# A change to a kernel

A Trainium2 kernel in Tile for eight cores. Each change is traced through the code before it is run; then its result is given, and at the end why.

## The inputs

From the reference program:

~~~python
kernel_name = 'mk_flamingo_gated_d1_seqx_r8_82ab09'
~~~

The reference program's inputs, by name, type and shape, before any split over the cores:

~~~text
x: bfloat16 [8, 128, 256]
ctx_2048: bfloat16 [8, 128, 256]
g_xattn: bfloat16 [1]
g_ffn: bfloat16 [1]
L0_xattn_Wq: bfloat16 [128, 128]
L0_xattn_bq: bfloat16 [128]
L0_xattn_Wk: bfloat16 [128, 128]
L0_xattn_bk: bfloat16 [128]
L0_xattn_Wv: bfloat16 [128, 128]
L0_xattn_bv: bfloat16 [128]
L0_xattn_Wo: bfloat16 [128, 128]
L0_xattn_bo: bfloat16 [128]
L0_ffn_w_router: bfloat16 [256, 32]
L0_ffn_corr_bias: bfloat16 [32]
L0_ffn_gate_w: bfloat16 [32, 256, 176]
L0_ffn_up_w: bfloat16 [32, 256, 176]
L0_ffn_down_w: bfloat16 [32, 176, 256]
L0_ffn_sh_gate_w: bfloat16 [256, 352]
L0_ffn_sh_up_w: bfloat16 [256, 352]
L0_ffn_sh_down_w: bfloat16 [352, 256]
~~~

## The kernel

This version passes the check below.

~~~python
import numpy as np
from concourse import bass, mybir
from concourse.libnrt import (
    PhysicalAddress,
    get_dma_mask_from_physical,
    logical_to_physical_core_id,
)
from concourse.masks import make_identity
BF = mybir.dt.bfloat16
F32 = mybir.dt.float32
F16 = mybir.dt.float16
I32 = mybir.dt.int32
ACT = mybir.ActivationFunctionType
ALU = mybir.AluOpType
AX = mybir.AxisListType
ET = mybir.EngineType
PE, POOL = ET.PE, ET.Pool
B, C, T = 8, 128, 256
NH, KC = 16, 8
SCALE = 1.0 / np.sqrt(KC)
E, M = 32, 176
NG, EG = 4, 8
NJ = EG * M // 128
EPS = 1e-5
def input_shard_spec():
    core = ("core_a", "core_b", "hbm")
    return {"x": (core, None, None), "ctx_2048": (core, None, None)}
def softmax_true_max(tc, nc, rot, psb, ident, hbf, q, kk, va, o_f):
    with tc.For_i(0, NH) as h:
        qm = rot.tile([128, T], F16, name="qm")
        nc.vector.tensor_scalar(
            out=qm[:], in0=q[:], scalar1=hbf[:, bass.ds(h, 1)], scalar2=None, op0=ALU.mult
        )
        for tt in range(2):
            f_ps = psb.tile([128, T], F32, name="f_ps", tag="b")
            nc.tensor.matmul(f_ps[:], qm[:, tt * 128 : (tt + 1) * 128], kk[:], start=True, stop=True)
            nm = rot.tile([128, 1], F32, name="nm")
            nc.vector.reduce_max(out=nm[:], in_=f_ps[:], axis=AX.X)
            nc.vector.tensor_scalar(out=nm[:], in0=nm[:], scalar1=-float(SCALE), scalar2=None, op0=ALU.mult)
            fp = rot.tile([128, T], BF, name="fp")
            nc.scalar.activation(fp[:], f_ps[:], ACT.Exp, scale=float(SCALE), bias=nm[:])
            ft_ps = psb.tile([128, 2, 128], BF, name="ft_ps", tag="b")
            ft = rot.tile([128, 2, 128], BF, name="ft")
            for s in range(2):
                nc.tensor.transpose(ft_ps[:, s, :], fp[:, s * 128 : (s + 1) * 128], ident[:])
            nc.vector.tensor_copy(out=ft[:], in_=ft_ps[:])
            vh = rot.tile([128, 2, KC + 1], F16, name="vh")
            nc.vector.tensor_copy(out=vh[:, :, None, :], in_=va[:, :, bass.ds(h, 1), :])
            po = psb.tile([128, KC + 1], F32, name="po", tag="b")
            for s in range(2):
                nc.tensor.matmul(po[:], ft[:, s, :], vh[:, s, :], start=(s == 0), stop=(s == 1))
            nc.vector.tensor_copy(out=o_f[:, tt, bass.ds(h, 1), :], in_=po[:, None, :])
def kernel(tc, ins, outs):
    nc = tc.nc
    out = outs[0]
    A = "L0_xattn_"
    F = "L0_ffn_"
    with (
        nc.allow_non_contiguous_dma("bias columns"),
        tc.sbuf_pool(name="const", bufs=1) as const,
        tc.sbuf_pool(name="wts", bufs=1) as wts,
        tc.sbuf_pool(name="work", bufs=1) as work,
        tc.sbuf_pool(name="rot", bufs=6) as rot,
        tc.psum_pool(name="psb", bufs=5) as psb,
        tc.psum_pool(name="psm", bufs=1) as psm,
        tc.psum_pool(name="psx", bufs=1) as psx,
        tc.manual_schedule(engines={ET.PE, ET.Activation, ET.DVE, ET.Pool, ET.SP}),
    ):
        x_sb = work.tile([128, T], BF, name="x_sb")
        c_sb = work.tile([128, T], BF, name="c_sb")
        w4 = work.tile([128, 4, 128], BF, name="w4")
        bcol = work.tile([128, 4], BF, name="bcol")
        bk_b = work.tile([128, 1], BF, name="bk_b")
        bq_b = work.tile([128, 1], BF, name="bq_b")
        nc.scalar.preload_act_table_set("natural_log_exp_and_others")
        gts = work.tile([128, 2], BF, name="gts")
        cb_b = work.tile([128, E], BF, name="cb_b")
        wr_b = work.tile([128, 2, E], BF, name="wr_b")
        shg = wts.tile([128, 2, 352], BF, name="shg")
        shu = wts.tile([128, 2, 352], BF, name="shu")
        shd = wts.tile([128, 3, 256], BF, name="shd")
        gs_, us_, gw, uw, dw = [], [], [], [], []
        for g in range(NG):
            gs_.append(wts.tile([128, EG, 2, M], BF, name=f"gs{g}"))
            us_.append(wts.tile([128, EG, 2, M], BF, name=f"us{g}"))
            gw.append(wts.tile([128, 2, EG, M], BF, name=f"gw{g}"))
            uw.append(wts.tile([128, 2, EG, M], BF, name=f"uw{g}"))
            dw.append(wts.tile([128, NJ, 256], BF, name=f"dw{g}"))
        def load_gu(stage, g, nm):
            es = slice(g * EG, (g + 1) * EG)
            nc.sync.dma_start(out=stage[g][:], in_=ins[F + nm][es].rearrange("e (p k) m -> p e k m", k=2))
        def load_d(g):
            es = slice(g * EG, (g + 1) * EG)
            nc.sync.dma_start(
                out=dw[g][:],
                in_=ins[F + "down_w"][es].rearrange("e m h -> (e m) h").rearrange("(p j) h -> p j h", j=NJ),
            )
        nc.sync.dma_start(out=x_sb[:], in_=ins["x"][0])
        nc.sync.dma_start(out=w4[:, 0, :], in_=ins[A + "Wk"][:, :])
        nc.sync.dma_start(out=w4[:, 1, :], in_=ins[A + "Wq"][:, :])
        nc.sync.dma_start(out=c_sb[:], in_=ins["ctx_2048"][0])
        nc.sync.dma_start(out=w4[:, 2, :], in_=ins[A + "Wv"][:, :])
        load_gu(gs_, 0, "gate_w")
        nc.sync.dma_start(out=w4[:, 3, :], in_=ins[A + "Wo"][:, :])
        nc.sync.dma_start(out=wr_b[:], in_=ins[F + "w_router"].rearrange("(k p) e -> p k e", k=2))
        nc.sync.dma_start(out=cb_b[:], in_=ins[F + "corr_bias"][None, :].to_broadcast((128, E)))
        nc.sync.dma_start(out=bcol[:, 2:3], in_=ins[A + "bv"][:, None])
        nc.sync.dma_start(out=bcol[:, 3:4], in_=ins[A + "bo"][:, None])
        load_gu(us_, 0, "up_w")
        nc.sync.dma_start(out=shg[:], in_=ins[F + "sh_gate_w"].rearrange("(p k) m -> p k m", k=2))
        nc.sync.dma_start(out=shu[:], in_=ins[F + "sh_up_w"].rearrange("(p k) m -> p k m", k=2))
        nc.sync.dma_start(
            out=shd[:, 0:2, :], in_=ins[F + "sh_down_w"][0:256].rearrange("(a p) h -> p a h", a=2)
        )
        nc.sync.dma_start(out=shd[:96, 2, :], in_=ins[F + "sh_down_w"][256:352])
        for g in range(1, NG):
            load_gu(gs_, g, "gate_w")
            load_gu(us_, g, "up_w")
            load_d(g - 1)
        load_d(NG - 1)
        nc.gpsimd.dma_start(out=bk_b[:], in_=ins[A + "bk"][:, None])
        ident = const.tile([128, 128], BF, name="ident")
        make_identity(nc, ident[:])
        nc.gpsimd.dma_start(out=bq_b[:], in_=ins[A + "bq"][:, None])
        nc.gpsimd.dma_start(out=gts[:, 0:1], in_=ins["g_xattn"][None, :].to_broadcast((128, 1)))
        nc.gpsimd.dma_start(out=gts[:, 1:2], in_=ins["g_ffn"][None, :].to_broadcast((128, 1)))
        every = work.tile([128, B, T], BF, name="every")
        nc.gpsimd.memset(every[:], 0.0)
        for g in range(NG):
            nc.gpsimd.tensor_copy(out=gw[g][:].rearrange("p k e m -> p e k m"), in_=gs_[g][:])
            nc.gpsimd.tensor_copy(out=uw[g][:].rearrange("p k e m -> p e k m"), in_=us_[g][:])
        eps_c = const.tile([128, 1], F32, name="eps_c")
        nc.vector.memset(eps_c[:], EPS)
        ones = const.tile([128, 128], BF, name="ones")
        nc.vector.memset(ones[:], 1.0)
        va = work.tile([128, 2, NH, KC + 1], F16, name="va")
        nc.vector.memset(va[:], 1.0)
        safe = work.tile([NH, 2], BF, name="safe")
        nc.vector.memset(safe[:], 1.0)
        def ln_scale(st, nm):
            mv = work.tile([128, 2], F32, name=nm + "mv")
            rs = work.tile([128, 1], F32, name=nm + "rs")
            nc.vector.bn_aggr(out=mv[:], in_=st)
            nc.scalar.activation(rs[:], mv[:, 1:2], ACT.Ln, bias=eps_c[:])
            nc.scalar.activation(rs[:], rs[:], ACT.Exp, scale=-0.5)
            return mv, rs
        mask1 = const.tile([128, 4], F32, name="mask1")
        nc.vector.reduce_sum(
            out=mask1[:], in_=ident[:].rearrange("p (i j r) -> p j i r", i=4, j=4, r=8), axis=AX.XY
        )
        st1 = work.tile([128, 6], F32, name="st1")
        nc.vector.bn_stats(out=st1[:], in_=x_sb[:])
        mv1, rs1 = ln_scale(st1[:], "l1")
        mask = const.tile([128, 4, 128], F16, name="mask")
        nc.vector.tensor_copy(out=mask[:], in_=mask1[:, :, None].to_broadcast((128, 4, 128)))
        wT = work.tile([128, 4, 128], BF, name="wT")
        def w_transpose(i, pool, tag):
            w_ps = pool.tile([128, 128], BF, name="w_ps", tag=tag)
            nc.tensor.transpose(w_ps[:], w4[:, i, :], ident[:])
            nc.vector.tensor_copy(out=wT[:, i, :], in_=w_ps[:])
        H2 = [slice(0, 128), slice(128, 256)]
        w_transpose(0, psb, "b")
        bkq = work.tile([128, 2], F32, name="bkq")
        nc.vector.tensor_copy(out=bkq[:, 0:1], in_=bk_b[:])
        wq_ps = psb.tile([128, 128], BF, name="wq_ps", tag="b")
        nc.tensor.transpose(wq_ps[:], w4[:, 1, :], ident[:])
        nc.scalar.copy(out=wT[:, 1, :], in_=wq_ps[:])
        xn = work.tile([128, T], F16, name="xn")
        kk = work.tile([128, T], F16, name="kk")
        q = work.tile([128, T], F16, name="q")
        km = work.tile([128, 4, T], F16, name="km")
        k_ps = [psb.tile([128, 128], F32, name=f"k_ps{s}", tag="b") for s in range(2)]
        q_ps = [psb.tile([128, 128], F32, name=f"q_ps{s}", tag="b") for s in range(2)]
        for s in range(2):
            nc.tensor.matmul(k_ps[s][:], wT[:, 0, :], c_sb[:, H2[s]], start=True, stop=True)
        for s in range(2):
            nc.vector.tensor_scalar(
                out=xn[:, H2[s]], in0=x_sb[:, H2[s]], scalar1=mv1[:, 0:1], scalar2=rs1[:],
                op0=ALU.subtract, op1=ALU.mult,
            )
            if s == 0:
                nc.vector.tensor_copy(out=bkq[:, 1:2], in_=bq_b[:])
            nc.tensor.matmul(q_ps[s][:], wT[:, 1, :], xn[:, H2[s]], start=True, stop=True)
        for s in range(2):
            nc.scalar.activation(kk[:, H2[s]], k_ps[s][:], ACT.Identity, bias=bkq[:, 0:1])
            nc.scalar.activation(q[:, H2[s]], q_ps[s][:], ACT.Identity, bias=bkq[:, 1:2])
            nc.vector.tensor_tensor(
                out=km[:, :, H2[s]], in0=mask[:], in1=kk[:, None, H2[s]].to_broadcast((128, 4, 128)), op=ALU.mult
            )
        pT = work.tile([128, 2, 2, NH, 128], BF, name="pT")
        def qk(sc, tt, s, i, j):
            nc.tensor.matmul(
                sc[:, j, :], km[32 * i : 32 * i + 32, j, H2[s]], q[32 * i : 32 * i + 32, H2[tt]],
                start=True, stop=True,
            )
        def expo(sc, tt, s, i, j0=0, j1=4):
            nc.scalar.activation(
                pT[:, tt, s, 4 * i + j0 : 4 * i + j1, :], sc[:, j0:j1, :], ACT.Exp, scale=float(SCALE)
            )
        def scores(tt, s, i):
            sc = psb.tile([128, 4, 128], F32, name="sc", tag="b")
            for j in range(4):
                qk(sc, tt, s, i, j)
            expo(sc, tt, s, i)
        def pv(o_ps, tt, i):
            for h in range(4 * i, 4 * i + 4):
                for s in range(2):
                    nc.tensor.matmul(
                        o_ps[:, h, :], pT[:, tt, s, h, :], va[:, s, h, :], start=(s == 0), stop=(s == 1)
                    )
        for j0 in (0, 2):
            sc = psb.tile([128, 4, 128], F32, name="sc", tag="b")
            for j in (j0, j0 + 1):
                qk(sc, 0, 0, 0, j)
            expo(sc, 0, 0, 0, j0, j0 + 2)
        for i in range(1, 4):
            scores(0, 0, i)
        hb = const.tile([128, NH], BF, name="hb")
        nc.vector.reduce_max(out=hb[:], in_=ident[:].rearrange("p (h r) -> p h r", r=KC), axis=AX.X)
        hbf = const.tile([128, NH], F32, name="hbf")
        nc.vector.tensor_copy(out=hbf[:], in_=hb[:])
        identh = const.tile([128, 128], F16, name="identh")
        nc.vector.tensor_copy(out=identh[:], in_=ident[:])
        sq = work.tile([128, 2, T], BF, name="sq")
        nc.vector.tensor_tensor(out=sq[:, 0, :], in0=q[:], in1=q[:], op=ALU.mult)
        w_transpose(2, psb, "b")
        nc.vector.tensor_tensor(out=sq[:, 1, :], in0=kk[:], in1=kk[:], op=ALU.mult)
        scores(0, 1, 0)
        v_ps = psm.tile([128, 2, 128], F32, name="v_ps", tag="m")
        for s in range(2):
            nc.tensor.matmul(v_ps[:, s, :], c_sb[:, H2[s]], wT[:, 2, :], start=True, stop=True)
        for s in range(2):
            nc.vector.tensor_copy(out=va[:, s, :, 0:KC], in_=v_ps[:, s, :].rearrange("p (h k) -> p h k", h=NH))
        tg = const.tile([128, 2], F32, name="tg")
        for i in range(1, 4):
            scores(0, 1, i)
        nc.scalar.activation(tg[:], gts[:], ACT.Exp, scale=2.0)
        w_transpose(3, psb, "b")
        scores(1, 0, 0)
        x2_ps = [psx.tile([128, 128], F32, name="x2_ps0", tag="x0"), None]
        o_ps0 = psx.tile([128, NH, KC + 1], F32, name="o_ps0", tag="x1")
        st2 = work.tile([128, 2, 6], F32, name="st2")
        oT = [work.tile([128, 128], F16, name=f"oT{tt}") for tt in range(2)]
        o_sbs = [work.tile([128, NH, KC], F16, name=f"o_sb{tt}") for tt in range(2)]
        def residual(tt):
            nc.tensor.matmul(x2_ps[tt][:], ident[:], x_sb[:, H2[tt]], start=True, stop=False)
        def normalize(tt, o, pool, tag):
            rec = work.tile([128, NH], F32, name="rec")
            nc.vector.reciprocal(out=rec[:], in_=o[:, :, KC])
            o_sb = o_sbs[tt]
            nc.vector.scalar_tensor_tensor(
                out=o_sb[:], in0=o[:, :, 0:KC], scalar=tg[:, 0:1],
                in1=rec[:, :, None].to_broadcast((128, NH, KC)), op0=ALU.mult, op1=ALU.mult,
            )
            if tt == 1:
                bn2(0)
            oT_ps = pool.tile([128, 128], F16, name="oT_ps", tag=tag)
            nc.tensor.transpose(oT_ps[:], o_sb[:].rearrange("p h k -> p (h k)"), identh[:])
            nc.vector.tensor_copy(out=oT[tt][:], in_=oT_ps[:])
        def project(tt):
            nc.tensor.matmul(x2_ps[tt][:], wT[:, 3, :], oT[tt][:], start=False, stop=True)
        def bn2(tt):
            nc.vector.bn_stats(out=st2[:, tt, :], in_=x2_ps[tt][:])
        n_ps = psm.tile([NH, 2, T], F32, name="n_ps", tag="m")
        nc.tensor.matmul(n_ps[:], hb[:], sq[:], start=True, stop=True)
        nmax = work.tile([NH, 2], F32, name="nmax")
        nc.vector.reduce_max(out=nmax[:], in_=n_ps[:], axis=AX.X)
        nc.vector.tensor_scalar(
            out=safe[:, 0:1], in0=nmax[:, 0:1], scalar1=nmax[:, 1:2], scalar2=float((60.0 / SCALE) ** 2),
            op0=ALU.mult, op1=ALU.is_le,
        )
        scores(1, 0, 1)
        scores(1, 0, 2)
        nc.vector.tensor_scalar(out=tg[:], in0=tg[:], scalar1=1.0, scalar2=None, op0=ALU.add)
        nc.vector.reciprocal(out=tg[:], in_=tg[:])
        nc.vector.tensor_scalar(out=tg[:], in0=tg[:], scalar1=-2.0, scalar2=1.0, op0=ALU.mult, op1=ALU.add)
        for i in range(2):
            pv(o_ps0, 0, i)
        scores(1, 0, 3)
        scores(1, 1, 0)
        c_ps = psm.tile([1, 1], F32, name="c_ps", tag="m")
        nc.tensor.matmul(c_ps[:], safe[:, 0:1], safe[:, 1:2], start=True, stop=True)
        safe_i = work.tile([1, 1], I32, name="safe_i")
        nc.vector.tensor_copy(out=safe_i[:], in_=c_ps[:])
        scores(1, 1, 1)
        scores(1, 1, 2)
        for i in range(2, 4):
            pv(o_ps0, 0, i)
        scores(1, 1, 3)
        residual(0)
        o_ps1 = psm.tile([128, NH, KC + 1], F32, name="o_ps1", tag="m")
        pv(o_ps1, 1, 0)
        normalize(0, o_ps0[:], psb, "b")
        pv(o_ps1, 1, 1)
        cnt = nc.values_load(safe_i[0:1, 0:1], min_val=0, max_val=16)
        for i in range(2, 4):
            pv(o_ps1, 1, i)
        with tc.If(cnt < 16, preferred_fallthrough_block=False):
            o_f = work.tile([128, 2, NH, KC + 1], F32, name="o_f")
            softmax_true_max(tc, nc, rot, psb, ident, hbf, q, kk, va, o_f)
            nc.vector.tensor_copy(out=o_ps1[:], in_=o_f[:, 1])
            normalize(0, o_f[:, 0], psb, "b")
        project(0)
        x2_ps[1] = psx.tile([128, 128], F32, name="x2_ps1", tag="x1")
        residual(1)
        xr_ps = psb.tile([128, 2, 128], BF, name="xr_ps", tag="b")
        for tt in range(2):
            nc.tensor.transpose(xr_ps[:, tt, :], x_sb[:, H2[tt]], ident[:])
        xr = work.tile([128, 2, 128], BF, name="xr")
        nc.scalar.copy(out=xr[:], in_=xr_ps[:])
        cs_ps = psb.tile([128, E], F32, name="cs_ps", tag="b")
        for tt in range(2):
            nc.tensor.matmul(cs_ps[:], ones[:], wr_b[:, tt, :], start=(tt == 0), stop=(tt == 1))
        cs = work.tile([128, E], F32, name="cs")
        nc.scalar.copy(out=cs[:], in_=cs_ps[:])
        normalize(1, o_ps1[:], psb, "b")
        ow_ps = psb.tile([128, E], F32, name="ow_ps", tag="b")
        for tt in range(2):
            nc.tensor.matmul(
                ow_ps[:], o_sbs[tt][:].rearrange("p h k -> p (h k)"), wr_b[:, tt, :],
                start=(tt == 0), stop=(tt == 1),
            )
        ow = work.tile([128, E], F16, name="ow")
        nc.scalar.copy(out=ow[:], in_=ow_ps[:])
        project(1)
        bn2(1)
        def keep_busy(n, width):
            for _ in range(n):
                nc.tensor.matmul(
                    busy[:, :width], gw[0][:, 0].rearrange("p e m -> p (e m)")[:, 0:128],
                    gs_[0][:].rearrange("p e k m -> p (e k m)")[:, 0:width], start=True, stop=True,
                )
        busy = psb.tile([128, 512], F32, name="busy", tag="b")
        keep_busy(1, 512)
        lg_ps = psm.tile([128, E + 1], F32, name="lg_ps", tag="m")
        for tt in range(2):
            nc.tensor.matmul(lg_ps[:, 0:E], xr[:, tt, :], wr_b[:, tt, :], start=(tt == 0), stop=False)
        nc.tensor.matmul(lg_ps[:, 0:E], wT[:, 3, :], ow[:], start=False, stop=True)
        nc.tensor.matmul(lg_ps[:, E : E + 1], wT[:, 3, :], bcol[:, 2:3], start=True, stop=True)
        keep_busy(2, 512)
        keep_busy(1, 256)
        mv2, rs2 = ln_scale(st2[:], "l2")
        warm = work.tile([128, 1], F32, name="warm")
        nc.scalar.activation(warm[:], rs2[:], ACT.Silu)
        x2c = work.tile([128, T], F16, name="x2c")
        for tt in range(2):
            nc.vector.tensor_scalar(
                out=x2c[:, H2[tt]], in0=x2_ps[tt][:], scalar1=mv2[:, 0:1], scalar2=None, op0=ALU.subtract
            )
        diag = work.tile([128, 128], F16, name="diag")
        nc.vector.tensor_scalar(out=diag[:], in0=identh[:], scalar1=rs2[:], scalar2=None, op0=ALU.mult)
        nlg = work.tile([128, E], F32, name="nlg")
        nc.vector.scalar_tensor_tensor(
            out=nlg[:], in0=cs[:], scalar=mv2[:, 0:1], in1=lg_ps[:, 0:E], op0=ALU.mult, op1=ALU.subtract
        )
        nrs = work.tile([128, 1], F32, name="nrs")
        nc.vector.tensor_scalar(out=nrs[:], in0=rs2[:], scalar1=-0.5, scalar2=None, op0=ALU.mult)
        th = work.tile([128, E], F32, name="th")
        nc.scalar.activation(th[:], nlg[:], ACT.Tanh, scale=nrs[:])
        boe = work.tile([128, 1], F32, name="boe")
        nc.vector.tensor_scalar(out=boe[:], in0=lg_ps[:, E : E + 1], scalar1=bcol[:, 3:4], scalar2=None, op0=ALU.add)
        boe2 = work.tile([128, 1], F32, name="boe2")
        nc.vector.tensor_tensor(out=boe2[:], in0=boe[:], in1=tg[:, 0:1], op=ALU.mult)
        htg = const.tile([128, 1], F32, name="htg")
        nc.vector.tensor_scalar(out=htg[:], in0=tg[:, 1:2], scalar1=0.5, scalar2=None, op0=ALU.mult)
        cbp = work.tile([128, E], F32, name="cbp")
        nc.vector.tensor_scalar(out=cbp[:], in0=cb_b[:], scalar1=0.5, scalar2=None, op0=ALU.add)
        xT_ps = [psb.tile([128, 128], F32, name=f"xT_ps{k}", tag="b") for k in range(2)]
        xT = work.tile([128, 2, 128], F16, name="xT")
        for k in range(2):
            nc.tensor.matmul(
                xT_ps[k][:], x2c[:].rearrange("p (h k) -> p k h", k=2)[:, k, :], diag[:], start=True, stop=True
            )
        y_ps = [psx.tile([128, 128], F32, name=f"y_ps{tt}", tag=f"x{tt}") for tt in range(2)]
        for tt in range(2):
            nc.tensor.matmul(y_ps[tt][:], ident[:], x_sb[:, H2[tt]], start=True, stop=False)
            nc.tensor.matmul(y_ps[tt][:], wT[:, 3, :], oT[tt][:], start=False, stop=False)
        for k in range(2):
            nc.vector.tensor_copy(out=xT[:, k, :], in_=xT_ps[k][:])
        n_down = [0]
        total = 3 + NG * NJ
        def spans(n, widths):
            out_, a = [], 0
            while a < n:
                b = a
                while b < n and widths[b] == widths[a]:
                    b += 1
                out_.append((widths[a], slice(a, b)))
                a = b
            return out_
        def gu(js, widths, lhs_g, lhs_u, cbg=None, evac=False, scale=1.0):
            n = len(js)
            g_ps = psb.tile([128, 4, 128], F32, name="g_ps", tag="b")
            u_ps = psb.tile([128, 4, 128], F32, name="u_ps", tag="b")
            for ps_, lhs in ((g_ps, lhs_g), (u_ps, lhs_u)):
                for a, j in enumerate(js):
                    for k in range(2):
                        nc.tensor.matmul(
                            ps_[: widths[a], a, :], lhs(k, j), xT[:, k, :], start=(k == 0), stop=(k == 1)
                        )
            sg = rot.tile([128, 4, 128], BF, name="sg")
            hh = rot.tile([128, 4, 128], BF, name="hh")
            for w, sl in spans(n, widths):
                nc.scalar.activation(sg[:w, sl], g_ps[:w, sl], ACT.Silu)
            u = u_ps
            if evac:
                u = rot.tile([128, 4, 128], BF, name="u_sb")
                for w, sl in spans(n, widths):
                    nc.scalar.activation(
                        u[:w, sl], u_ps[:w, sl], ACT.Copy, scale=scale if isinstance(scale, float) else scale[:w]
                    )
            if cbg is not None:
                sc_ = rot.tile([128, 4, 128], BF, name="sc_")
                nc.vector.tensor_tensor(
                    out=sc_[:, :n], in0=sg[:, :n], in1=cbg[:, None, :].to_broadcast((128, n, 128)), op=ALU.mult
                )
                sg = sc_
            def mul():
                for w, sl in spans(n, widths):
                    nc.vector.tensor_tensor(out=hh[:w, sl], in0=u[:w, sl], in1=sg[:w, sl], op=ALU.mult)
                return hh
            return mul
        def comb_mul(hh, n, g):
            h2 = rot.tile([128, 4, 128], BF, name="h2")
            nc.vector.tensor_tensor(
                out=h2[:, :n], in0=hh[:, :n], in1=cb[:, g, None, :].to_broadcast((128, n, 128)), op=ALU.mult
            )
            return h2
        def down(hh, js, widths, rhs):
            n = len(js)
            n_down[0] += n
            last = n_down[0] == total
            order = [(a, tt) for a in range(n) for tt in range(2)]
            if last:
                order.sort(key=lambda at: at[1])
            for a, tt in order:
                nc.tensor.matmul(
                    y_ps[tt][:], hh[: widths[a], a, :], rhs(js[a])[:, H2[tt]], start=False,
                    stop=last and a == n - 1,
                )
        W4 = [128] * 4
        batches = [(g, js) for g in range(NG) for js in (range(0, 4), range(4, 8), range(8, 11))]
        def routed_gu(b, cbg=None, evac=False):
            g, js = batches[b]
            return gu(
                js, W4,
                lambda k, j: gw[g][:, k].rearrange("p e (q j) -> p j (e q)", j=NJ)[:, j],
                lambda k, j: uw[g][:, k].rearrange("p e (q j) -> p j (e q)", j=NJ)[:, j],
                cbg, evac,
            )
        def routed_down(b, h2):
            g, js = batches[b]
            down(h2, js, W4, lambda j: dw[g][:, j, :])
        sh_w = [128, 128, 96]
        sh_mul = gu(
            range(3), sh_w,
            lambda k, j: shg[:, k, j * 128 : j * 128 + sh_w[j]],
            lambda k, j: shu[:, k, j * 128 : j * 128 + sh_w[j]],
            evac=True, scale=tg[:, 1:2],
        )
        sfc = work.tile([128, E], F32, name="sfc")
        nc.vector.scalar_tensor_tensor(out=sfc[:], in0=th[:], scalar=0.5, in1=cbp[:], op0=ALU.mult, op1=ALU.add)
        sig = work.tile([128, E], F32, name="sig")
        nc.vector.tensor_scalar(out=sig[:], in0=th[:], scalar1=htg[:], scalar2=htg[:], op0=ALU.mult, op1=ALU.add)
        f = sfc[:].rearrange("p (g e) -> p g e", e=4)
        ps = work.tile([128, 8, 6], F32, name="ps")
        nc.vector.tensor_tensor(out=ps[:, :, 0:3], in0=f[:, :, 0:3], in1=f[:, :, 1:4], op=ALU.add)
        nc.vector.tensor_tensor(out=ps[:, :, 3:5], in0=f[:, :, 0:2], in1=f[:, :, 2:4], op=ALU.add)
        nc.vector.tensor_tensor(out=ps[:, :, 5:6], in0=f[:, :, 0:1], in1=f[:, :, 3:4], op=ALU.add)
        gs = work.tile([128, 8], F32, name="gs")
        nc.vector.reduce_max(out=gs[:], in_=ps[:], axis=AX.X)
        muls = [routed_gu(b, evac=True) for b in range(2)]
        g8 = work.tile([128, 8], F32, name="g8")
        nc.vector.max(out=g8[:], in_=gs[:])
        pen = work.tile([128, 8], F32, name="pen")
        nc.vector.tensor_scalar(
            out=pen[:], in0=gs[:], scalar1=g8[:, 3:4], scalar2=-1e30, op0=ALU.is_lt, op1=ALU.mult
        )
        mk = work.tile([128, E], F32, name="mk")
        nc.vector.tensor_tensor(
            out=mk[:].rearrange("p (g e) -> p g e", e=4), in0=f, in1=pen[:, :, None].to_broadcast((128, 8, 4)),
            op=ALU.add,
        )
        m8 = work.tile([128, 8], F32, name="m8")
        nc.vector.max(out=m8[:], in_=mk[:])
        comb = work.tile([128, E, 16], BF, name="comb")
        cb_ps = psm.tile([128, NG, 128], BF, name="cb_ps", tag="m")
        cb = work.tile([128, NG, 128], BF, name="cb")
        def expand(e0, e1):
            n = e1 - e0
            nc.vector.scalar_tensor_tensor(
                out=comb[:, e0:e1, :],
                in0=mk[:, e0:e1, None].to_broadcast((128, n, 16)),
                scalar=m8[:, 5:6],
                in1=sig[:, e0:e1, None].to_broadcast((128, n, 16)),
                op0=ALU.is_ge,
                op1=ALU.mult,
            )
        def expand_t(g0, g1):
            for g in range(g0, g1):
                nc.tensor.transpose(
                    cb_ps[:, g, :], comb[:].rearrange("p e r -> p (e r)")[:, g * 128 : (g + 1) * 128], ident[:]
                )
        expand(0, EG)
        expand_t(0, 1)
        expand(EG, E)
        sh_h = sh_mul()
        nc.vector.tensor_copy(out=cb[:, 0, :], in_=cb_ps[:, 0, :])
        muls.append(routed_gu(2, evac=True))
        expand_t(1, NG)
        down(sh_h, range(3), sh_w, lambda j: shd[: sh_w[j], j, :])
        h2s = [comb_mul(muls[b](), len(batches[b][1]), 0) for b in range(2)]
        nc.vector.tensor_copy(out=cb[:, 1:, :], in_=cb_ps[:, 1:, :])
        h2s.append(comb_mul(muls[2](), len(batches[2][1]), 0))
        LAG = 3
        nb = len(batches)
        done = 0
        for b in range(3, nb):
            h2s.append(routed_gu(b, cb[:, batches[b][0], :])())
            while done <= b - LAG:
                routed_down(done, h2s[done])
                done += 1
        while done < nb:
            routed_down(done, h2s[done])
            done += 1
        y = work.tile([128, T], BF, name="y")
        nc.vector.tensor_scalar(out=y[:, H2[0]], in0=y_ps[0][:], scalar1=boe2[:], scalar2=None, op0=ALU.add)
        nc.scalar.activation(y[:, H2[1]], y_ps[1][:], ACT.Identity, bias=boe2[:])
        with tc.collective(replica_groups=[list(range(8))], shared_outs=[every[:]], sems=1) as cc:
            (recv,) = cc.sems
            for arm in tc.SwitchCoreId([POOL], n=256):
                rank = arm.logical % 8
                lg0 = arm.logical - rank
                par = arm.node_id_4 & 1
                src = arm.pa.phys
                dst = logical_to_physical_core_id(lg0, par, trn_type="TRN2")
                pa = PhysicalAddress.from_phys(dst, node_id=arm.node_id_4)
                if rank:
                    cc.remote_dma(
                        every[:, rank, :], y[:], remote_sem=recv, pid=pa.pnc, routing_id=pa.rid,
                        dma_engine_mask=get_dma_mask_from_physical(src, dst),
                    )
                else:
                    inc = sum(
                        bin(
                            get_dma_mask_from_physical(
                                logical_to_physical_core_id(lg0 + r, par, trn_type="TRN2"), dst
                            )
                        ).count("1")
                        for r in range(1, 8)
                    )
                    cc.wait_entry_barrier(synchronizes=[every[:]])
                    cc.wait_inc(recv, inc, acquire=[every[:]])
        nc.scalar.dma_start(out=out[0], in_=y[:])
        nc.sync.dma_start(out=out[1:8].rearrange("b c t -> c b t"), in_=every[:, 1:8, :])
~~~

## The check

Each version is built for the chip and then run in the instruction-level simulator with its race detector on. The run must end, and the outputs must be finite and agree with the reference within bounds. A version can fail by a data race, a semaphore race, a deadlock, NaN or inf, wrong values, a read of memory that it has not written, or a refusal by the build. The simulator fills memory that was never written with NaN and refuses most reads of bytes that still belong to an earlier tile. Tile gives a tile its slot at its first write; tiles of one tag take their slots in the order in which the code first writes them, while other ready work may be reordered; a deadlock over slots is found when the kernel is built. The race detector takes semaphore waits and drains, with what follows from them, as order. Queue order serves between TensorE's matmuls and transposes, except in the row-tile case below; on another engine it does not order a compute instruction's write after an earlier compute instruction's read, whatever the distance. It also counts as data races, when nothing orders them, two engines on one PSUM bank and 32-partition quadrant, reads included; two matmuls from different row tiles of one tiling mode into one bank and quadrant; and two Pool instructions in which different Q7 cores both read or both write the same 16 partitions, the cores being counted from each operand's start partition. A wait on an engine's compute instruction covers its earlier compute instructions. Most reads of SBUF or PSUM bytes last written under another tensor's name are refused, padding included.

## Change 1, to the kernel above

~~~diff
--- before.py
+++ after.py
@@ -314,6 +314,10 @@
         cs = work.tile([128, E], F32, name="cs")
         nc.scalar.copy(out=cs[:], in_=cs_ps[:])
         normalize(1, o_ps1[:], psb, "b")
+        htg = const.tile([128, 1], F32, name="htg")
+        nc.vector.tensor_scalar(out=htg[:], in0=tg[:, 1:2], scalar1=0.5, scalar2=None, op0=ALU.mult)
+        cbp = work.tile([128, E], F32, name="cbp")
+        nc.vector.tensor_scalar(out=cbp[:], in0=cb_b[:], scalar1=0.5, scalar2=None, op0=ALU.add)
         ow_ps = psb.tile([128, E], F32, name="ow_ps", tag="b")
         for tt in range(2):
             nc.tensor.matmul(
@@ -340,8 +344,7 @@
         keep_busy(2, 512)
         keep_busy(1, 256)
         mv2, rs2 = ln_scale(st2[:], "l2")
-        warm = work.tile([128, 1], F32, name="warm")
-        nc.scalar.activation(warm[:], rs2[:], ACT.Silu)
+        nc.scalar.preload_act_table_set("silu_and_others")
         x2c = work.tile([128, T], F16, name="x2c")
         for tt in range(2):
             nc.vector.tensor_scalar(
@@ -357,14 +360,6 @@
         nc.vector.tensor_scalar(out=nrs[:], in0=rs2[:], scalar1=-0.5, scalar2=None, op0=ALU.mult)
         th = work.tile([128, E], F32, name="th")
         nc.scalar.activation(th[:], nlg[:], ACT.Tanh, scale=nrs[:])
-        boe = work.tile([128, 1], F32, name="boe")
-        nc.vector.tensor_scalar(out=boe[:], in0=lg_ps[:, E : E + 1], scalar1=bcol[:, 3:4], scalar2=None, op0=ALU.add)
-        boe2 = work.tile([128, 1], F32, name="boe2")
-        nc.vector.tensor_tensor(out=boe2[:], in0=boe[:], in1=tg[:, 0:1], op=ALU.mult)
-        htg = const.tile([128, 1], F32, name="htg")
-        nc.vector.tensor_scalar(out=htg[:], in0=tg[:, 1:2], scalar1=0.5, scalar2=None, op0=ALU.mult)
-        cbp = work.tile([128, E], F32, name="cbp")
-        nc.vector.tensor_scalar(out=cbp[:], in0=cb_b[:], scalar1=0.5, scalar2=None, op0=ALU.add)
         xT_ps = [psb.tile([128, 128], F32, name=f"xT_ps{k}", tag="b") for k in range(2)]
         xT = work.tile([128, 2, 128], F16, name="xT")
         for k in range(2):
@@ -512,6 +507,10 @@
         h2s = [comb_mul(muls[b](), len(batches[b][1]), 0) for b in range(2)]
         nc.vector.tensor_copy(out=cb[:, 1:, :], in_=cb_ps[:, 1:, :])
         h2s.append(comb_mul(muls[2](), len(batches[2][1]), 0))
+        boe = work.tile([128, 1], F32, name="boe")
+        nc.vector.tensor_scalar(out=boe[:], in0=lg_ps[:, E : E + 1], scalar1=bcol[:, 3:4], scalar2=None, op0=ALU.add)
+        boe2 = work.tile([128, 1], F32, name="boe2")
+        nc.vector.tensor_tensor(out=boe2[:], in0=boe[:], in1=tg[:, 0:1], op=ALU.mult)
         LAG = 3
         nb = len(batches)
         done = 0
~~~

### Trace

1. Hunks in order.
   - Hunk 1: `htg` (const, [128,1] F32) and `cbp` (work, [128,32] F32) move up, to after `normalize(1, ...)`. They read `tg[:, 1:2]` and `cb_b`.
   - Hunk 2: the tile `warm` and its Silu activation go; `nc.scalar.preload_act_table_set("silu_and_others")` comes in on ScalarE.
   - Hunk 3: `boe`, `boe2`, `htg` and `cbp` leave the place after `th`.
   - Hunk 4: `boe` and `boe2` come back after `h2s.append(comb_mul(muls[2](), ...))`. `boe` reads `lg_ps[:, E : E + 1]`, a psm tile of tag "m".

2. Hunk 1: are the sources written by then? `tg` gets its last write in the `scalar1=-2.0, scalar2=1.0` instruction, before `pv(o_ps0, 0, 0)`, and VectorE issues it well ahead. `cb_b` comes whole from `to_broadcast((128, E))` on the sync queue; Tile adds the semaphore wait. Consumers `sfc` and `sig` still come later. Both operands and results are SBUF, and start at partition 0. Nothing here can read early.

3. Hunk 2: does anything read `warm`? No printed line does. The removed activation waited on `rs2`, but `diag` and `nrs` read `rs2` themselves and so have their own dependency. The following `th` uses Tanh, and later ones Silu, Copy and Identity. The Trainium skill's page on ScalarE's LUTs says that a missing function gives a wrong result without a fault, but that a back-end pass normally puts a load before each activation that needs one. Whether `silu_and_others` holds Tanh affects extra loads under that pass; the set's contents are not printed. The preceding Ln and Exp of `ln_scale` are ahead of the preload in ScalarE order. No fault is shown.

4. Hunks 3 and 4, data first. `boe` reads column 32 of `lg_ps`, written by `nc.tensor.matmul(lg_ps[:, E : E + 1], wT[:, 3, :], bcol[:, 2:3], start=True, stop=True)`. `boe2` is needed only by the two `y` instructions after the last down batch, so moving it is harmless to its consumers. One PSUM tensor input is legal on VectorE.

5. Does the slot of `lg_ps` still hold at the new place? `psm` is opened with `bufs=1`, and tag "m" is used in order by `v_ps`, `n_ps`, `c_ps`, `o_ps1`, `lg_ps`, `cb_ps`. There is one slot. Before the change, the last accesses to `lg_ps` were `nlg` and `boe`, both ahead of the first write of `cb_ps` in `expand_t(0, 1)`. Now `boe` is written in the code after `expand_t(0, 1)`, after `expand_t(1, NG)`, and after both copies out of `cb_ps`.

6. Following the slot: the first transpose into `cb_ps[:, 0, :]` claims the slot, so it needs the release of `lg_ps`. That release depends on every accessor of `lg_ps`, `boe` included. So PE's transpose waits for VectorE's `boe`.

7. Can `boe` run before that? Its own inputs are ready. But the kernel opens `tc.manual_schedule(engines={ET.PE, ET.Activation, ET.DVE, ET.Pool, ET.SP})`, which names DVE, so its order is the written order. Ahead of `boe` on VectorE stand `expand(EG, E)`, `sh_mul()`, then `nc.vector.tensor_copy(out=cb[:, 0, :], in_=cb_ps[:, 0, :])`. This copy needs the transpose of group 0. The cycle: transpose 0 → release of `lg_ps` → `boe` → copy of `cb[:, 0]` → transpose 0. VectorE's queue is strict FIFO, so the chip would not break it either.

8. Could another slot break the cycle? Trip counts: one slot, two tiles live at once. The bank of "x0" and "x1" belongs to `y_ps`, and "b" is another pool. Nothing gives `cb_ps` a second bank. The earlier handovers (`c_ps` read by `safe_i` before `o_ps1`; `o_ps1` read by `normalize(1, ...)` before `lg_ps`) each have their last read ahead of the next write, so only this pair is crossed.

9. Could it appear instead as a read of bytes that now belong to `cb_ps`? That would need the slot to be handed over before `boe`, against the release rule in step 6; the wait for the slot is met first.

10. Space: `warm` frees 32 bytes a partition and nothing else grows.

11. Weighing: hunks 1 and 2 hold up. The late read of `lg_ps` closes a cycle over the single "m" slot on every schedule that keeps VectorE's written order. The forecast is a deadlock, most likely found when the kernel is built.

Verdict before the run: it deadlocks (chance of passing: 4 in 100).

### Result

The version deadlocked.

~~~text
concourse.bass_interp.DeadlockException: Deadlock detected!
Tile cb_ps_686 (needed by I-689, InstMatmult from kernel.py::496) is waiting for a slot of tag 'm' of pool 'psm' (bufs=1); all of that tag's slots are held by lg_ps_562.
If the tiles on a line above must be live at the same time, raise bufs= for their tag or give some of them another tag.
Core 0, ins I-693, InstTensorCopy from kernel.py::503 deadlocked waiting for instruction I-689, InstMatmult from kernel.py::496 to complete in instruction I-693
Core 0, ins I-696, InstMatmult from kernel.py::393 deadlocked waiting for instruction I-689, InstMatmult from kernel.py::496 to start in instruction I-696
Core 0, ins I-697, InstMatmult from kernel.py::393 deadlocked waiting for instruction I-696, InstMatmult from kernel.py::393 to start in instruction I-697
Core 0, ins I-698, InstMatmult from kernel.py::393 deadlocked waiting for instruction I-697, InstMatmult from kernel.py::393 to start in instruction I-698
Core 0, ins I-701, InstMatmult from kernel.py::393 deadlocked waiting for instruction I-697, InstMatmult from kernels/tile
~~~

## Trying a fix

Steps 5 to 7 found it: `lg_ps_562` holds the only "m" slot, transpose I-689 (line 496) needs it for `cb_ps_686`, and copy I-693 (line 503) awaits I-689 ahead of `boe`. `boe` must precede that copy; before `comb`, it stays late and only `boe2` remains below.

~~~diff
--- before.py
+++ after.py
@@ -479,4 +479,6 @@
         m8 = work.tile([128, 8], F32, name="m8")
         nc.vector.max(out=m8[:], in_=mk[:])
+        boe = work.tile([128, 1], F32, name="boe")
+        nc.vector.tensor_scalar(out=boe[:], in0=lg_ps[:, E : E + 1], scalar1=bcol[:, 3:4], scalar2=None, op0=ALU.add)
         comb = work.tile([128, E, 16], BF, name="comb")
         cb_ps = psm.tile([128, NG, 128], BF, name="cb_ps", tag="m")
@@ -508,6 +510,4 @@
         nc.vector.tensor_copy(out=cb[:, 1:, :], in_=cb_ps[:, 1:, :])
         h2s.append(comb_mul(muls[2](), len(batches[2][1]), 0))
-        boe = work.tile([128, 1], F32, name="boe")
-        nc.vector.tensor_scalar(out=boe[:], in0=lg_ps[:, E : E + 1], scalar1=bcol[:, 3:4], scalar2=None, op0=ALU.add)
         boe2 = work.tile([128, 1], F32, name="boe2")
         nc.vector.tensor_tensor(out=boe2[:], in0=boe[:], in1=tg[:, 0:1], op=ALU.mult)
~~~

The last read of `lg_ps` now stands before the first write of `cb_ps`, and nothing ahead of it on VectorE waits for a transpose into `cb_ps`, so the slot can pass on. `boe2` reads only SBUF tiles and still precedes both `y` instructions. No tile is added and no slot count changes. The remaining risk is the explicit preload of `silu_and_others` before Tanh, which the deadlock may have hidden; it looks small. Chance of passing: 92 in 100.

The patched version passed the check.

The patched version passed, so with `boe` ahead of `comb` the "m" slot passes on and the check accepts the rest; it was not run on a chip. The patch cures the fault. It gives up the late place of `boe`, which again stands before the first transpose into `cb_ps`, and keeps `boe2` late. Between `expand(0, EG)` and `expand_t(0, 1)` would serve too. The preload was not tested alone.

## Why change 1 failed

One slot serves every tile of tag "m", and the first write of the next tile waits for all accessors of the tile before it, a read written later in the code included. The rule comes from Tile's slot release, and the written order of VectorE from `tc.manual_schedule(...)`. Before the change `boe` stood ahead of `xT_ps`, and so ahead of every wait for `cb_ps`. The build stops while the instructions are being ordered, so no program exists and nothing reaches a chip.

The trace in hindsight. The forecast was right. Steps 5 to 7 decided it, and they hold: `nlg` and `boe` are the only readers of `lg_ps`.

The message settles step 9: the slot wait came first, with no stale read. Step 3 left open whether `silu_and_others` holds Tanh. The runs do not answer that, but the patched version keeps the preload and passed the check. Hunk 1's moves of `htg` and `cbp` also stay in it.

To carry over. When a read of a tile is moved later, check whether a later tile of its tag needs the same slot before the new place, and whether the reading engine, in its written order ahead of that read, waits directly or through another engine for the first write of that later tile.
